# A change to a kernel

A Trainium2 kernel in Tile for eight cores. Each change is traced through the code before it is run; then its result is given, and at the end why.

## The inputs

From the reference program:

~~~python
kernel_name = 'mk_xattn_seq_d1_seqx_r2_822750'
~~~

The reference program's inputs, by name, type and shape, before any split over the cores:

~~~text
x: bfloat16 [16, 512, 512]
ctx_1024: bfloat16 [16, 512, 512]
mask_Bx1xSxS2_fk1: bfloat16 [16, 1, 512, 512]
L0_xattn_Wq: bfloat16 [512, 1024]
L0_xattn_bq: bfloat16 [1024]
L0_xattn_Wk: bfloat16 [512, 1024]
L0_xattn_bk: bfloat16 [1024]
L0_xattn_Wv: bfloat16 [512, 1024]
L0_xattn_bv: bfloat16 [1024]
L0_xattn_Wo: bfloat16 [1024, 512]
L0_xattn_bo: bfloat16 [512]
L0_xattn_gamma: bfloat16 [512]
L0_xattn_beta: bfloat16 [512]
~~~

## The kernel

This version passes the check below.

~~~python
import concourse.bass as bass
from concourse import mybir
from concourse.libnrt import ArmIdentity
from concourse.replica_groups import get_dma_mask_from_physical
BF = mybir.dt.bfloat16
F32 = mybir.dt.float32
AF = mybir.ActivationFunctionType
ALU = mybir.AluOpType
ET = mybir.EngineType
GROUPS = [list(range(8))]
CORES = ("core_a", "core_b", "hbm")
LN_EPS = 1e-5
def input_shard_spec():
    return {
        "x": (CORES, None, None),
        "ctx_1024": (CORES, None, None),
        "mask_Bx1xSxS2_fk1": (CORES, None, None, None),
    }
def route_to_rank0(arm, cores):
    rank = arm.logical % 8
    root = cores[arm.logical - rank]
    return rank, root.pa, get_dma_mask_from_physical(int(arm), int(root))
def kernel(tc, ins, outs):
    nc = tc.nc
    x, ctx, mask = ins["x"], ins["ctx_1024"], ins["mask_Bx1xSxS2_fk1"]
    w = {k: (ins["L0_xattn_" + k][:] if k[0] in "bg" else ins["L0_xattn_" + k][:, :]) for k in ("Wq", "bq", "Wk", "bk", "Wv", "bv", "Wo", "bo", "gamma", "beta")}
    out = outs[0][:, :, :]
    NB, NP, KT = 2, 8, 4
    from contextlib import ExitStack
    with ExitStack() as es:
        const = es.enter_context(tc.sbuf_pool(name="const", bufs=1))
        work = es.enter_context(tc.sbuf_pool(name="work", bufs=2))
        ps = es.enter_context(tc.tile_pool(name="ps", bufs=2, space=bass.MemoryType.PSUM))
        xT = [const.tile([128, KT, 512], BF, name=f"xT{b}") for b in range(NB)]
        cT = [const.tile([128, KT, 512], BF, name=f"cT{b}") for b in range(NB)]
        mT = [const.tile([128, KT, 512], BF, name=f"mT{b}") for b in range(NB)]
        Wq = const.tile([128, KT, 1024], BF, name="Wq")
        Wk = const.tile([128, KT, 1024], BF, name="Wk")
        Wv = const.tile([128, KT, 1024], BF, name="Wv")
        Wo = const.tile([128, 8, 512], BF, name="Wo")
        bvec = const.tile([24, 128], BF, name="bvec")
        bo = const.tile([1, 512], BF, name="bo")
        gam = const.tile([128, 512], BF, name="gam")
        bet = const.tile([128, 512], BF, name="bet")
        xr = const.tile([128, 4, 512], BF, name="xr")
        boB = const.tile([128, 512], BF, name="boB")
        every = [[const.tile([128, 8, 512], BF, name=f"every{b}{t}") for t in range(4)] for b in range(NB)]
        ident = const.tile([128, 128], BF, name="ident")
        ones1 = const.tile([1, 128], BF, name="ones1")
        epsh = const.tile([128, 2], F32, name="epsh")
        bT = const.tile([128, 24], F32, name="bT")
        recips = const.tile([128, NB * NP * 2, 4], F32, name="recips")
        V = [const.tile([128, KT, 2, 66], BF, name=f"V{i}") for i in range(3)]
        def wcols(name, c0, c1):
            return w[name][:, c0:c1].rearrange("(k p) n -> p k n", p=128)
        nc.gpsimd.memset(ident[:], 0.0)
        nc.gpsimd.affine_select(out=ident[:], in_=ident[:], compare_op=ALU.not_equal, fill=1.0, base=0,
                                pattern=[[-1, 128]], channel_multiplier=1)
        nc.gpsimd.memset(ones1[:], 1.0)
        for v in V:
            nc.gpsimd.memset(v[:, :, :, 64:65], 1.0)
        nc.sync.dma_start_transpose(xT[0][:], x[0])
        nc.scalar.dma_start(out=Wq[:, :, 0:256], in_=wcols("Wq", 0, 256))
        nc.sync.dma_start_transpose(cT[0][:], ctx[0])
        nc.scalar.dma_start(out=Wk[:, :, 0:256], in_=wcols("Wk", 0, 256))
        for i, n in enumerate(("bq", "bk", "bv")):
            nc.gpsimd.dma_start(out=bvec[8 * i:8 * i + 8, :], in_=w[n].rearrange("(t p) -> t p", p=128))
        nc.scalar.dma_start(out=Wv[:, :, 0:256], in_=wcols("Wv", 0, 256))
        nc.sync.dma_start_transpose(mT[0][:], mask[0, 0])
        for n, t in (("Wq", Wq), ("Wk", Wk), ("Wv", Wv)):
            nc.sync.dma_start(out=t[:, :, 256:1024], in_=wcols(n, 256, 1024))
        nc.sync.dma_start_transpose(xT[1][:], x[1])
        nc.sync.dma_start_transpose(cT[1][:], ctx[1])
        nc.sync.dma_start_transpose(mT[1][:], mask[1, 0])
        nc.sync.dma_start(out=bo[:], in_=w["bo"].unsqueeze(0))
        nc.sync.dma_start(out=Wo[:], in_=w["Wo"].rearrange("(k p) n -> p k n", p=128))
        nc.sync.dma_start(out=xr[:], in_=x[0].rearrange("(t p) n -> p t n", p=128))
        nc.sync.dma_start(out=boB[:], in_=w["bo"].partition_broadcast(128))
        nc.sync.dma_start(out=gam[:], in_=w["gamma"].partition_broadcast(128))
        nc.sync.dma_start(out=bet[:], in_=w["beta"].partition_broadcast(128))
        if True:
            st = {}
            def biases():
                p = ps.tile([128, 24], BF, name="pj")
                nc.tensor.transpose(p[:], bvec[:], ident[0:24, 0:24])
                nc.vector.tensor_copy(bT[:], p[:])
            def proj(i, W, src, col, name):
                b, hp = divmod(i, NP)
                p = ps.tile([128, 512], F32, name="pj")
                for k in range(KT):
                    nc.tensor.matmul(p[:], W[:, k, hp * 128:hp * 128 + 128], src[b][:, k, :],
                                     start=(k == 0), stop=(k == KT - 1))
                st[name, i] = (p, col + hp)
            def proj_evict(i, name):
                p, col = st.pop((name, i))
                t = work.tile([128, 512], BF, name=name)
                nc.scalar.activation(t[:], p[:], AF.Identity, bias=bT[:, col:col + 1])
                st[name + "T", i] = t
            def vproj(i):
                b, hp = divmod(i, NP)
                p = ps.tile([128, KT, 128], F32, name="pj")
                for r in range(KT):
                    for k in range(KT):
                        nc.tensor.matmul(p[:, r, :], cT[b][:, k, r * 128:r * 128 + 128],
                                         Wv[:, k, hp * 128:hp * 128 + 128], start=(k == 0), stop=(k == KT - 1))
                st["v", i] = p
            def v_evict(i):
                p = st.pop(("v", i))
                nc.scalar.copy(V[i % 3][:, :, :, 0:64], p[:].rearrange("p r (h d) -> p r h d", h=2))
            def scores(i, kts):
                q, k_ = st["qT", i], st["kT", i]
                for kt in kts:
                    s = ps.tile([128, 2, 512], F32, name="sc")
                    for h in range(2):
                        r = slice(h * 64, h * 64 + 64)
                        nc.tensor.matmul(s[:, h, :], k_[r, kt * 128:kt * 128 + 128], q[r, :], start=True, stop=True)
                    st["s", i, kt] = s
            def masked(i, kts):
                b = i // NP
                m = work.tile([128, 2, 2, 512], F32, name="msk")
                for j, kt in enumerate(kts):
                    s = st.pop(("s", i, kt))
                    nc.vector.tensor_tensor(m[:, j], s[:], mT[b][:, kt, :].unsqueeze(1).to_broadcast([128, 2, 512]),
                                            ALU.mult)
                st["m", i, kts[0]] = m
            def expo(i, kts):
                if kts[0] == 0:
                    st["P", i] = work.tile([128, KT, 2, 512], BF, name="P")
                m = st.pop(("m", i, kts[0]))
                nc.scalar.activation(st["P", i][:, kts[0]:kts[0] + 2], m[:], AF.Exp, scale=0.125)
            def av(i, h):
                P, v = st["P", i], V[i % 3]
                a = ps.tile([128, 4, 65], F32, name="av")
                for t in range(4):
                    for k in range(KT):
                        nc.tensor.matmul(a[:, t, :], P[:, k, h, t * 128:t * 128 + 128], v[:, k, h, 0:65],
                                         start=(k == 0), stop=(k == KT - 1))
                st["a", i, h] = a
            def norm(i, h):
                a = st.pop(("a", i, h))
                if h == 0:
                    st["c", i] = work.tile([128, 4, 128], BF, name="c")
                r = recips[:, 2 * i + h, :]
                nc.vector.reciprocal(r, a[:, :, 64])
                nc.vector.tensor_tensor(st["c", i][:, :, h * 64:h * 64 + 64], a[:, :, 0:64],
                                        r.unsqueeze(2).to_broadcast([128, 4, 64]), ALU.mult)
            N = NB * NP
            def ctxT(i):
                c = st.pop(("c", i))
                p = ps.tile([128, 4, 128], BF, name="pj" if i + 1 < N else "av")
                for t in range(4):
                    nc.tensor.transpose(p[:, t, :], c[:, t, :], ident[:])
                st["ct", i] = p
            def ctxT_evict(i):
                b, hp = divmod(i, NP)
                if hp == 0:
                    st["CT", b] = work.tile([128, NP, 512], BF, name="CT")
                p = st.pop(("ct", i))
                nc.scalar.activation(st["CT", b][:, hp, :], p[:].rearrange("p t q -> p (t q)"), AF.Identity,
                                     bias=bT[:, 16 + hp:17 + hp])
            def outp(t):
                p = ps.tile([128, 512], F32, name="pj")
                for k in range(NP):
                    nc.tensor.matmul(p[:], st["CT", 0][:, k, t * 128:t * 128 + 128], Wo[:, k, :],
                                     start=(k == 0), stop=(k == NP - 1))
                xb = work.tile([128, 512], F32, name="xb")
                nc.gpsimd.tensor_tensor(xb[:], xr[:, t, :], boB[:], ALU.add)
                y = work.tile([128, 512], F32, name="y")
                nc.vector.tensor_tensor(y[:], p[:], xb[:], ALU.add)
                st["y", 0, t] = y[:]
            def outp_head(t, p):
                for k in range(KT):
                    nc.tensor.matmul(p[:, k * 128:k * 128 + 128], xT[1][:, k, t * 128:t * 128 + 128], ident[:],
                                     start=(k == 0), stop=False, skip_group_check=True)
                nc.tensor.matmul(p, ones1[:], bo[:], start=False, stop=False, skip_group_check=True)
                for k in range(NP - 1):
                    nc.tensor.matmul(p, st["CT", 1][:, k, t * 128:t * 128 + 128], Wo[:, k, :], start=False, stop=False,
                                     skip_group_check=True)
                st["y", 1, t] = p
            def outp_tail(t):
                k = NP - 1
                nc.tensor.matmul(st["y", 1, t], st["CT", 1][:, k, t * 128:t * 128 + 128], Wo[:, k, :], start=False,
                                 stop=True, skip_group_check=True)
            def ln_stats(b, t):
                y = st["y", b, t]
                bs = work.tile([128, 6], F32, name="bs")
                nc.vector.bn_stats(bs[:], y)
                mv = work.tile([128, 2], F32, name="mv", bufs=4)
                nc.vector.bn_aggr(mv[:], bs[:])
                rs = work.tile([128, 3], F32, name="rs", bufs=4)
                nc.gpsimd.tensor_scalar(rs[:, 0:1], mv[:, 1:2], LN_EPS, None, ALU.add)
                nc.gpsimd.tensor_tensor(rs[:, 1:2], rs[:, 0:1], epsh[:, 0:1], ALU.pow)
                nc.gpsimd.tensor_scalar(rs[:, 2:3], mv[:, 0:1], rs[:, 1:2], -1.0, ALU.mult, ALU.mult)
                st["rs", b, t] = rs
            def ln_out(b, t):
                rs = st.pop(("rs", b, t))
                z = work.tile([128, 512], BF, name="z")
                nc.scalar.activation(z[:], st.pop(("y", b, t)), AF.Identity, bias=rs[:, 2:3], scale=rs[:, 1:2])
                z2 = work.tile([128, 512], BF, name="z2")
                o = work.tile([128, 512], BF, name="o", bufs=4)
                eng = nc.gpsimd if b == 0 else nc.vector
                eng.tensor_tensor(z2[:], z[:], gam[:], ALU.mult)
                eng.tensor_tensor(o[:], z2[:], bet[:], ALU.add)
                st["f", b, t] = o
            cores = {}
            for j in range(128):
                cores[ArmIdentity(j, n=128).logical] = ArmIdentity(j, n=128)
            def exchange(b, t):
                mine, e, recv = st.pop(("f", b, t)), every[b][t], cc.sems[b * 4 + t]
                dst = out.rearrange("(r two) (t p) f -> two t p r f", two=2, p=128)[b, t]
                for arm in tc.SwitchCoreId([ET.Pool, ET.SP], n=128):
                    rank, root, mask = route_to_rank0(arm, cores)
                    if rank:
                        cc.remote_dma(e[:, rank, :], mine[:], remote_sem=recv, pid=root.pnc, routing_id=root.rid,
                                      dma_engine_mask=mask)
                    else:
                        if (b, t) == (0, 0):
                            cc.wait_entry_barrier(synchronizes=[])
                        incs = sum(route_to_rank0(cores[arm.logical + r], cores)[2].bit_count() for r in range(1, 8))
                        nc.sync.dma_start(out=dst[:, 0], in_=mine[:])
                        cc.wait_inc(recv, incs, acquire=[e[:]])
                        nc.sync.dma_start(out=dst[:, 1:8], in_=e[:, 1:8])
            nc.vector.memset(epsh[:], -0.5)
            warm = work.tile([128, 1], F32, name="warm")
            nc.scalar.activation(warm[:], epsh[:, 0:1], AF.Exp)
            biases()
            N = NB * NP
            proj(0, Wq, xT, 0, "q"); proj(0, Wk, cT, 8, "k")
            proj_evict(0, "q"); proj_evict(0, "k")
            vproj(0); v_evict(0)
            lo, hi = (0, 1), (2, 3)
            cc = None
            for i in range(N):
                b, hp = divmod(i, NP)
                nxt = i + 1 < N
                if i == 6:
                    cc = es.enter_context(tc.collective(replica_groups=GROUPS, sems=8,
                                                        shared_outs=[e[:] for row in every for e in row]))
                scores(i, lo)
                masked(i, lo)
                if nxt:
                    proj(i + 1, Wq, xT, 0, "q"); proj_evict(i + 1, "q")
                if i >= 1:
                    av(i - 1, 0); norm(i - 1, 0); av(i - 1, 1); norm(i - 1, 1)
                expo(i, lo)
                if b == 1 and hp in (2, 3, 5, 6):
                    t = (2, 3, 5, 6).index(hp)
                    ln_stats(0, t); ln_out(0, t); exchange(0, t)
                if not nxt:
                    ctxT(i - 1); ctxT_evict(i - 1)
                scores(i, hi)
                masked(i, hi)
                if nxt:
                    proj(i + 1, Wk, cT, 8, "k"); proj_evict(i + 1, "k")
                    vproj(i + 1); v_evict(i + 1)
                else:
                    for t in range(2):
                        outp_head(t, ps.tile([128, 512], F32, name="pj")[:])
                expo(i, hi)
                if i >= 1 and nxt:
                    ctxT(i - 1); ctxT_evict(i - 1)
                if b == 1 and hp in (1, 2, 4, 5):
                    outp((1, 2, 4, 5).index(hp))
            i = N - 1
            o2 = ps.tile([128, 2, 512], F32, name="sc")
            for t in range(2):
                outp_head(2 + t, o2[:, t, :])
            for h in range(2):
                av(i, h); norm(i, h)
            ctxT(i); ctxT_evict(i)
            for t in range(4):
                outp_tail(t)
                ln_stats(1, t)
                if t:
                    ln_out(1, t - 1); exchange(1, t - 1)
            ln_out(1, 3); exchange(1, 3)
~~~

## The check

Each version is built for the chip and then run in the instruction-level simulator with its race detector on. The run must end, and the outputs must be finite and agree with the reference within bounds. A version can fail by a data race, a semaphore race, a deadlock, NaN or inf, wrong values, a read of memory that it has not written, or a refusal by the build. The simulator fills memory that was never written with NaN and refuses most reads of bytes that still belong to an earlier tile. Tile gives a tile its slot at its first write; tiles of one tag take their slots in the order in which the code first writes them, while other ready work may be reordered; a deadlock over slots is found when the kernel is built.

## Change 1, to the kernel above

~~~diff
--- before.py
+++ after.py
@@ -42,30 +42,35 @@
         bo = const.tile([1, 512], BF, name="bo")
         gam = const.tile([128, 512], BF, name="gam")
         bet = const.tile([128, 512], BF, name="bet")
+        boB = const.tile([128, 512], BF, name="boB")
         xr = const.tile([128, 4, 512], BF, name="xr")
-        boB = const.tile([128, 512], BF, name="boB")
-        every = [[const.tile([128, 8, 512], BF, name=f"every{b}{t}") for t in range(4)] for b in range(NB)]
+        every = [const.tile([128, 7, 512], BF, name=f"every{t}") for t in range(4)]
         ident = const.tile([128, 128], BF, name="ident")
         ones1 = const.tile([1, 128], BF, name="ones1")
         epsh = const.tile([128, 2], F32, name="epsh")
         bT = const.tile([128, 24], F32, name="bT")
-        recips = const.tile([128, NB * NP * 2, 4], F32, name="recips")
-        V = [const.tile([128, KT, 2, 66], BF, name=f"V{i}") for i in range(3)]
+        recips = const.tile([128, 128], F32, name="recips")
+        V1 = [const.tile([128, KT, 2, 66], BF, name=f"V1_{i}") for i in range(NP)]
+        V0 = [const.tile([128, KT, 2, 66], BF, name=f"V0_{i}") for i in range(3)]
         def wcols(name, c0, c1):
             return w[name][:, c0:c1].rearrange("(k p) n -> p k n", p=128)
+        def rows(t):
+            return t.rearrange("(t p) n -> p t n", p=128)
         nc.gpsimd.memset(ident[:], 0.0)
         nc.gpsimd.affine_select(out=ident[:], in_=ident[:], compare_op=ALU.not_equal, fill=1.0, base=0,
                                 pattern=[[-1, 128]], channel_multiplier=1)
+        nc.vector.memset(epsh[:], -0.5)
         nc.gpsimd.memset(ones1[:], 1.0)
-        for v in V:
+        for v in V0 + V1:
             nc.gpsimd.memset(v[:, :, :, 64:65], 1.0)
-        nc.sync.dma_start_transpose(xT[0][:], x[0])
+        cr = work.tile([128, 4, 512], BF, name="msk")
+        nc.sync.dma_start(out=xr[:], in_=rows(x[0]))
         nc.scalar.dma_start(out=Wq[:, :, 0:256], in_=wcols("Wq", 0, 256))
-        nc.sync.dma_start_transpose(cT[0][:], ctx[0])
+        nc.sync.dma_start(out=cr[:], in_=rows(ctx[0]))
         nc.scalar.dma_start(out=Wk[:, :, 0:256], in_=wcols("Wk", 0, 256))
         for i, n in enumerate(("bq", "bk", "bv")):
             nc.gpsimd.dma_start(out=bvec[8 * i:8 * i + 8, :], in_=w[n].rearrange("(t p) -> t p", p=128))
-        nc.scalar.dma_start(out=Wv[:, :, 0:256], in_=wcols("Wv", 0, 256))
+        nc.sync.dma_start(out=Wv[:, :, 0:256], in_=wcols("Wv", 0, 256))
         nc.sync.dma_start_transpose(mT[0][:], mask[0, 0])
         for n, t in (("Wq", Wq), ("Wk", Wk), ("Wv", Wv)):
             nc.sync.dma_start(out=t[:, :, 256:1024], in_=wcols(n, 256, 1024))
@@ -74,113 +79,125 @@
         nc.sync.dma_start_transpose(mT[1][:], mask[1, 0])
         nc.sync.dma_start(out=bo[:], in_=w["bo"].unsqueeze(0))
         nc.sync.dma_start(out=Wo[:], in_=w["Wo"].rearrange("(k p) n -> p k n", p=128))
-        nc.sync.dma_start(out=xr[:], in_=x[0].rearrange("(t p) n -> p t n", p=128))
         nc.sync.dma_start(out=boB[:], in_=w["bo"].partition_broadcast(128))
         nc.sync.dma_start(out=gam[:], in_=w["gamma"].partition_broadcast(128))
         nc.sync.dma_start(out=bet[:], in_=w["beta"].partition_broadcast(128))
         if True:
             st = {}
+            def warm_up():
+                t = work.tile([128, 1], F32, name="warm")
+                nc.scalar.activation(t[:], epsh[:, 0:1], AF.Exp)
+                z = work.tile([128, 512], BF, name="z")
+                nc.vector.memset(z[:], 0.0)
+                p = ps.tile([128, 2, 512], F32, name="sc")
+                for j in range(9):
+                    nc.tensor.matmul(p[:, j % 2, :], z[:, 0:128], z[:], start=True, stop=True)
             def biases():
                 p = ps.tile([128, 24], BF, name="pj")
                 nc.tensor.transpose(p[:], bvec[:], ident[0:24, 0:24])
                 nc.vector.tensor_copy(bT[:], p[:])
-            def proj(i, W, src, col, name):
-                b, hp = divmod(i, NP)
+            def flip(src, dst, eng):
+                for k in range(KT):
+                    p = ps.tile([128, 4, 128], BF, name="pj" if k % 2 else "av")
+                    for t in range(4):
+                        nc.tensor.transpose(p[:, t, :], src[:, t, k * 128:k * 128 + 128], ident[:])
+                    if k % 2:
+                        nc.scalar.copy(dst[:, k, :], p[:].rearrange("p t q -> p (t q)"))
+                    else:
+                        nc.vector.tensor_copy(dst[:, k, :], p[:].rearrange("p t q -> p (t q)"))
+            def proj(b, hp, name):
+                W, src, col = (Wq, xT, 0) if name == "q" else (Wk, cT, 8)
                 p = ps.tile([128, 512], F32, name="pj")
                 for k in range(KT):
                     nc.tensor.matmul(p[:], W[:, k, hp * 128:hp * 128 + 128], src[b][:, k, :],
                                      start=(k == 0), stop=(k == KT - 1))
-                st[name, i] = (p, col + hp)
-            def proj_evict(i, name):
-                p, col = st.pop((name, i))
-                t = work.tile([128, 512], BF, name=name)
-                nc.scalar.activation(t[:], p[:], AF.Identity, bias=bT[:, col:col + 1])
-                st[name + "T", i] = t
-            def vproj(i):
-                b, hp = divmod(i, NP)
+                t = work.tile([128, 512], BF, name=f"{name}{b}", bufs=2 if b == 0 else NP)
+                nc.scalar.activation(t[:], p[:], AF.Identity, bias=bT[:, col + hp:col + hp + 1])
+                st[name, b, hp] = t
+            def vproj(b, hp):
                 p = ps.tile([128, KT, 128], F32, name="pj")
                 for r in range(KT):
                     for k in range(KT):
                         nc.tensor.matmul(p[:, r, :], cT[b][:, k, r * 128:r * 128 + 128],
                                          Wv[:, k, hp * 128:hp * 128 + 128], start=(k == 0), stop=(k == KT - 1))
-                st["v", i] = p
-            def v_evict(i):
-                p = st.pop(("v", i))
-                nc.scalar.copy(V[i % 3][:, :, :, 0:64], p[:].rearrange("p r (h d) -> p r h d", h=2))
-            def scores(i, kts):
-                q, k_ = st["qT", i], st["kT", i]
-                for kt in kts:
+                v = V0[hp % 3] if b == 0 else V1[hp]
+                nc.scalar.copy(v[:, :, :, 0:64], p[:].rearrange("p r (h d) -> p r h d", h=2))
+                st["v", b, hp] = v
+            def qkv(b, hp):
+                proj(b, hp, "q"); proj(b, hp, "k"); vproj(b, hp)
+            def scores(u, half):
+                b, hp, q0, nq = u
+                q, k_ = st["q", b, hp], st["k", b, hp]
+                kn = 512 // nq
+                nch = KT // kn
+                if half == 0:
+                    st["P", u] = work.tile([128, nch, 2, 512], BF, name="P")
+                m = work.tile([128, 2, 2, 512], F32, name="msk")
+                for j in range(2):
+                    ch = half * 2 + j
                     s = ps.tile([128, 2, 512], F32, name="sc")
-                    for h in range(2):
-                        r = slice(h * 64, h * 64 + 64)
-                        nc.tensor.matmul(s[:, h, :], k_[r, kt * 128:kt * 128 + 128], q[r, :], start=True, stop=True)
-                    st["s", i, kt] = s
-            def masked(i, kts):
-                b = i // NP
-                m = work.tile([128, 2, 2, 512], F32, name="msk")
-                for j, kt in enumerate(kts):
-                    s = st.pop(("s", i, kt))
-                    nc.vector.tensor_tensor(m[:, j], s[:], mT[b][:, kt, :].unsqueeze(1).to_broadcast([128, 2, 512]),
+                    for kk in range(kn):
+                        kt = ch * kn + kk
+                        for h in range(2):
+                            r = slice(h * 64, h * 64 + 64)
+                            nc.tensor.matmul(s[:, h, kk * nq:kk * nq + nq], k_[r, kt * 128:kt * 128 + 128],
+                                             q[r, q0:q0 + nq], start=True, stop=True)
+                    mk = mT[b][:, ch * kn:ch * kn + kn, q0:q0 + nq]
+                    nc.vector.tensor_tensor(m[:, j].rearrange("p h (k q) -> p h k q", k=kn),
+                                            s[:].rearrange("p h (k q) -> p h k q", k=kn),
+                                            mk.unsqueeze(1).to_broadcast([128, 2, kn, nq]), ALU.mult)
+                nc.scalar.activation(st["P", u][:, half * 2:half * 2 + 2], m[:], AF.Exp, scale=0.125)
+            def attend(u):
+                b, hp, q0, nq = u
+                kn, nt = 512 // nq, nq // 128
+                P, v = st.pop(("P", u)), st["v", b, hp]
+                c = work.tile([128, nt, 128], BF, name="c")
+                hs = [(0,), (1,)] if nt == 4 else [(0, 1)]
+                for grp in hs:
+                    ng = len(grp)
+                    a = ps.tile([128, ng, nt, 65], F32, name="av")
+                    for g, h in enumerate(grp):
+                        for t in range(nt):
+                            for k in range(KT):
+                                off = (k % kn) * nq + t * 128
+                                nc.tensor.matmul(a[:, g, t, :], P[:, k // kn, h, off:off + 128], v[:, k, h, 0:65],
+                                                 start=(k == 0), stop=(k == KT - 1))
+                    r0 = st.get("nrec", 0)
+                    st["nrec"] = r0 + 4
+                    r = recips[:, r0:r0 + 4].rearrange("p (g t) -> p g t", g=ng)
+                    nc.vector.reciprocal(r, a[:, :, :, 64])
+                    o = c[:, :, grp[0] * 64:grp[0] * 64 + 64 * ng].rearrange("p t (g d) -> p g t d", g=ng)
+                    nc.vector.tensor_tensor(o, a[:, :, :, 0:64], r.unsqueeze(3).to_broadcast([128, ng, nt, 64]),
                                             ALU.mult)
-                st["m", i, kts[0]] = m
-            def expo(i, kts):
-                if kts[0] == 0:
-                    st["P", i] = work.tile([128, KT, 2, 512], BF, name="P")
-                m = st.pop(("m", i, kts[0]))
-                nc.scalar.activation(st["P", i][:, kts[0]:kts[0] + 2], m[:], AF.Exp, scale=0.125)
-            def av(i, h):
-                P, v = st["P", i], V[i % 3]
-                a = ps.tile([128, 4, 65], F32, name="av")
-                for t in range(4):
+                if (b, q0) not in st:
+                    st[b, q0] = work.tile([128, NP, nq], BF, name=f"CT{b}", bufs=1 if b == 0 else 2)
+                p = ps.tile([128, nt, 128], BF, name="av" if u == units[-1] else "pj")
+                for t in range(nt):
+                    nc.tensor.transpose(p[:, t, :], c[:, t, :], ident[:])
+                nc.scalar.activation(st[b, q0][:, hp, :], p[:].rearrange("p t q -> p (t q)"), AF.Identity,
+                                     bias=bT[:, 16 + hp:17 + hp])
+            def ctx_tile(b, t, k):
+                if b == 0:
+                    return st[0, 0][:, k, t * 128:t * 128 + 128]
+                return st[1, (t // 2) * 256][:, k, (t % 2) * 128:(t % 2) * 128 + 128]
+            def outp(b, t, p=None, ks=range(NP), via_pe=False):
+                if p is None:
+                    p = ps.tile([128, 512], F32, name="pj")[:]
+                if via_pe and 0 in ks:
                     for k in range(KT):
-                        nc.tensor.matmul(a[:, t, :], P[:, k, h, t * 128:t * 128 + 128], v[:, k, h, 0:65],
-                                         start=(k == 0), stop=(k == KT - 1))
-                st["a", i, h] = a
-            def norm(i, h):
-                a = st.pop(("a", i, h))
-                if h == 0:
-                    st["c", i] = work.tile([128, 4, 128], BF, name="c")
-                r = recips[:, 2 * i + h, :]
-                nc.vector.reciprocal(r, a[:, :, 64])
-                nc.vector.tensor_tensor(st["c", i][:, :, h * 64:h * 64 + 64], a[:, :, 0:64],
-                                        r.unsqueeze(2).to_broadcast([128, 4, 64]), ALU.mult)
-            N = NB * NP
-            def ctxT(i):
-                c = st.pop(("c", i))
-                p = ps.tile([128, 4, 128], BF, name="pj" if i + 1 < N else "av")
-                for t in range(4):
-                    nc.tensor.transpose(p[:, t, :], c[:, t, :], ident[:])
-                st["ct", i] = p
-            def ctxT_evict(i):
-                b, hp = divmod(i, NP)
-                if hp == 0:
-                    st["CT", b] = work.tile([128, NP, 512], BF, name="CT")
-                p = st.pop(("ct", i))
-                nc.scalar.activation(st["CT", b][:, hp, :], p[:].rearrange("p t q -> p (t q)"), AF.Identity,
-                                     bias=bT[:, 16 + hp:17 + hp])
-            def outp(t):
-                p = ps.tile([128, 512], F32, name="pj")
-                for k in range(NP):
-                    nc.tensor.matmul(p[:], st["CT", 0][:, k, t * 128:t * 128 + 128], Wo[:, k, :],
-                                     start=(k == 0), stop=(k == NP - 1))
-                xb = work.tile([128, 512], F32, name="xb")
-                nc.gpsimd.tensor_tensor(xb[:], xr[:, t, :], boB[:], ALU.add)
-                y = work.tile([128, 512], F32, name="y")
-                nc.vector.tensor_tensor(y[:], p[:], xb[:], ALU.add)
-                st["y", 0, t] = y[:]
-            def outp_head(t, p):
-                for k in range(KT):
-                    nc.tensor.matmul(p[:, k * 128:k * 128 + 128], xT[1][:, k, t * 128:t * 128 + 128], ident[:],
-                                     start=(k == 0), stop=False, skip_group_check=True)
-                nc.tensor.matmul(p, ones1[:], bo[:], start=False, stop=False, skip_group_check=True)
-                for k in range(NP - 1):
-                    nc.tensor.matmul(p, st["CT", 1][:, k, t * 128:t * 128 + 128], Wo[:, k, :], start=False, stop=False,
-                                     skip_group_check=True)
-                st["y", 1, t] = p
-            def outp_tail(t):
-                k = NP - 1
-                nc.tensor.matmul(st["y", 1, t], st["CT", 1][:, k, t * 128:t * 128 + 128], Wo[:, k, :], start=False,
-                                 stop=True, skip_group_check=True)
+                        nc.tensor.matmul(p[:, k * 128:k * 128 + 128], xT[b][:, k, t * 128:t * 128 + 128], ident[:],
+                                         start=(k == 0), stop=False, skip_group_check=True)
+                    nc.tensor.matmul(p, ones1[:], bo[:], start=False, stop=False, skip_group_check=True)
+                for k in ks:
+                    nc.tensor.matmul(p, ctx_tile(b, t, k), Wo[:, k, :], start=(k == 0 and not via_pe),
+                                     stop=(k == NP - 1), skip_group_check=True)
+                st["y", b, t] = p
+                if not via_pe:
+                    xb = work.tile([128, 512], F32, name="xb")
+                    nc.gpsimd.tensor_tensor(xb[:], xr[:, t, :], boB[:], ALU.add)
+                    y = work.tile([128, 512], F32, name="y")
+                    nc.vector.tensor_tensor(y[:], p, xb[:], ALU.add)
+                    st["y", b, t] = y[:]
             def ln_stats(b, t):
                 y = st["y", b, t]
                 bs = work.tile([128, 6], F32, name="bs")
@@ -192,13 +209,12 @@
                 nc.gpsimd.tensor_tensor(rs[:, 1:2], rs[:, 0:1], epsh[:, 0:1], ALU.pow)
                 nc.gpsimd.tensor_scalar(rs[:, 2:3], mv[:, 0:1], rs[:, 1:2], -1.0, ALU.mult, ALU.mult)
                 st["rs", b, t] = rs
-            def ln_out(b, t):
+            def ln_out(b, t, eng):
                 rs = st.pop(("rs", b, t))
                 z = work.tile([128, 512], BF, name="z")
                 nc.scalar.activation(z[:], st.pop(("y", b, t)), AF.Identity, bias=rs[:, 2:3], scale=rs[:, 1:2])
                 z2 = work.tile([128, 512], BF, name="z2")
-                o = work.tile([128, 512], BF, name="o", bufs=4)
-                eng = nc.gpsimd if b == 0 else nc.vector
+                o = work.tile([128, 512], BF, name="o", bufs=3)
                 eng.tensor_tensor(z2[:], z[:], gam[:], ALU.mult)
                 eng.tensor_tensor(o[:], z2[:], bet[:], ALU.add)
                 st["f", b, t] = o
@@ -206,71 +222,75 @@
             for j in range(128):
                 cores[ArmIdentity(j, n=128).logical] = ArmIdentity(j, n=128)
             def exchange(b, t):
-                mine, e, recv = st.pop(("f", b, t)), every[b][t], cc.sems[b * 4 + t]
+                mine, e, recv = st.pop(("f", b, t)), every[t], st["cc"].sems[t]
+                cc = st["cc"]
                 dst = out.rearrange("(r two) (t p) f -> two t p r f", two=2, p=128)[b, t]
                 for arm in tc.SwitchCoreId([ET.Pool, ET.SP], n=128):
                     rank, root, mask = route_to_rank0(arm, cores)
                     if rank:
-                        cc.remote_dma(e[:, rank, :], mine[:], remote_sem=recv, pid=root.pnc, routing_id=root.rid,
+                        cc.remote_dma(e[:, rank - 1, :], mine[:], remote_sem=recv, pid=root.pnc, routing_id=root.rid,
                                       dma_engine_mask=mask)
                     else:
-                        if (b, t) == (0, 0):
+                        if t == 0:
                             cc.wait_entry_barrier(synchronizes=[])
                         incs = sum(route_to_rank0(cores[arm.logical + r], cores)[2].bit_count() for r in range(1, 8))
                         nc.sync.dma_start(out=dst[:, 0], in_=mine[:])
                         cc.wait_inc(recv, incs, acquire=[e[:]])
-                        nc.sync.dma_start(out=dst[:, 1:8], in_=e[:, 1:8])
-            nc.vector.memset(epsh[:], -0.5)
-            warm = work.tile([128, 1], F32, name="warm")
-            nc.scalar.activation(warm[:], epsh[:, 0:1], AF.Exp)
+                        nc.sync.dma_start(out=dst[:, 1:8], in_=e[:])
+            def open_exchange():
+                st["ccm"] = tc.collective(replica_groups=GROUPS, sems=4, shared_outs=[e[:] for e in every])
+                st["cc"] = st["ccm"].__enter__()
+            def close_exchange():
+                st["ccm"].__exit__(None, None, None)
+            def finish(b, t, eng):
+                ln_out(b, t, eng)
+                exchange(b, t)
+            units = [(0, hp, 0, 512) for hp in range(NP)]
+            units += [(1, hp, q0, 256) for q0 in (0, 256) for hp in range(NP)]
+            warm_up()
+            flip(xr, xT[0], None)
+            proj(0, 0, "q")
+            flip(cr, cT[0], None)
             biases()
-            N = NB * NP
-            proj(0, Wq, xT, 0, "q"); proj(0, Wk, cT, 8, "k")
-            proj_evict(0, "q"); proj_evict(0, "k")
-            vproj(0); v_evict(0)
-            lo, hi = (0, 1), (2, 3)
-            cc = None
-            for i in range(N):
-                b, hp = divmod(i, NP)
-                nxt = i + 1 < N
+            proj(0, 0, "k")
+            vproj(0, 0)
+            todo = {
+                10: lambda: (outp(0, 0), ln_stats(0, 0)), 11: lambda: finish(0, 0, nc.gpsimd),
+                13: lambda: (outp(0, 1), ln_stats(0, 1)), 14: lambda: finish(0, 1, nc.gpsimd),
+                16: lambda: (outp(0, 2, via_pe=True), ln_stats(0, 2)), 17: lambda: finish(0, 2, nc.gpsimd),
+                18: lambda: (outp(0, 3, via_pe=True), ln_stats(0, 3)),
+                19: lambda: (finish(0, 3, nc.gpsimd), close_exchange()),
+                20: lambda: (outp(1, 0, via_pe=True), ln_stats(1, 0), open_exchange()),
+                21: lambda: finish(1, 0, nc.gpsimd),
+                22: lambda: (outp(1, 1, via_pe=True), ln_stats(1, 1)),
+                23: lambda: finish(1, 1, nc.gpsimd),
+            }
+            N = len(units)
+            for i, u in enumerate(units):
                 if i == 6:
-                    cc = es.enter_context(tc.collective(replica_groups=GROUPS, sems=8,
-                                                        shared_outs=[e[:] for row in every for e in row]))
-                scores(i, lo)
-                masked(i, lo)
-                if nxt:
-                    proj(i + 1, Wq, xT, 0, "q"); proj_evict(i + 1, "q")
-                if i >= 1:
-                    av(i - 1, 0); norm(i - 1, 0); av(i - 1, 1); norm(i - 1, 1)
-                expo(i, lo)
-                if b == 1 and hp in (2, 3, 5, 6):
-                    t = (2, 3, 5, 6).index(hp)
-                    ln_stats(0, t); ln_out(0, t); exchange(0, t)
-                if not nxt:
-                    ctxT(i - 1); ctxT_evict(i - 1)
-                scores(i, hi)
-                masked(i, hi)
-                if nxt:
-                    proj(i + 1, Wk, cT, 8, "k"); proj_evict(i + 1, "k")
-                    vproj(i + 1); v_evict(i + 1)
-                else:
-                    for t in range(2):
-                        outp_head(t, ps.tile([128, 512], F32, name="pj")[:])
-                expo(i, hi)
-                if i >= 1 and nxt:
-                    ctxT(i - 1); ctxT_evict(i - 1)
-                if b == 1 and hp in (1, 2, 4, 5):
-                    outp((1, 2, 4, 5).index(hp))
-            i = N - 1
-            o2 = ps.tile([128, 2, 512], F32, name="sc")
+                    open_exchange()
+                scores(u, 0)
+                if i < 7:
+                    proj(0, i + 1, "q")
+                elif i < 15:
+                    proj(1, i - 7, "q")
+                if i:
+                    attend(units[i - 1])
+                if u[3] == 512:
+                    scores(u, 1)
+                if i < 7:
+                    proj(0, i + 1, "k"); vproj(0, i + 1)
+                elif i < 15:
+                    proj(1, i - 7, "k"); vproj(1, i - 7)
+                if i in todo:
+                    todo[i]()
+            o2 = [ps.tile([128, 512], F32, name="pj") for t in range(2)]
             for t in range(2):
-                outp_head(2 + t, o2[:, t, :])
-            for h in range(2):
-                av(i, h); norm(i, h)
-            ctxT(i); ctxT_evict(i)
-            for t in range(4):
-                outp_tail(t)
-                ln_stats(1, t)
-                if t:
-                    ln_out(1, t - 1); exchange(1, t - 1)
-            ln_out(1, 3); exchange(1, 3)
+                outp(1, 2 + t, o2[t][:], range(NP - 1), True)
+            attend(units[-1])
+            for t in (2, 3):
+                outp(1, t, o2[t - 2][:], (NP - 1,), True)
+            ln_stats(1, 2); ln_stats(1, 3)
+            finish(1, 2, nc.vector)
+            finish(1, 3, nc.vector)
+            close_exchange()
~~~

### Trace

1. Hunks in diff order.
 - Const tiles: `every` becomes four `[128,7,512]`; `recips` is `[128,128]`; `V` splits into `V1` (8) and `V0` (3).
 - The `epsh` memset moves up. `cr` is new, under tag `msk`. `xr` and `cr` load plainly instead of transposed into `xT[0]` and `cT[0]`. The first `Wv` columns move to the sync queue.
 - New `warm_up` (tags `warm`, `z`, `sc`) and `flip` (tags `av`, `pj`).
 - `proj` absorbs `proj_evict`, `vproj` absorbs `v_evict`, and `scores`/`attend` work on units `(b,hp,q0,nq)`.
 - `outp` gains `via_pe`; `o` drops to 3 buffers.
 - `exchange` indexes `every[t]`, slot `rank - 1`, `sems[t]`, with two collectives opened by hand.
 - The driver has 24 units and a `todo` table, and the start-up calls are reordered.

2. PSUM and SBUF space. `pj` takes 2 banks, `sc` 2×2, and `av` 2 (4·65·4 = 1040 B), so 8 of 8 banks. In SBUF, `every` falls from 65536 to 28672 B per partition, while `q1`/`k1` add 16384 and the eight extra V tiles 8448. Net growth is negative or small, so no sum is needed.

3. `recips` indices. Batch 0 has 8 units × 2 groups × 4 = 64 columns, and batch 1 has 16 × 1 × 4 = 64. The last `r0` is 124, and 124+4 = 128 fits. The view `p (g t)` gives (1,4) or (2,2), matching `a[:, :, :, 64]`.

4. Half-width units. With nq=256, kn=2 and nch=2, `scores(u, 0)` runs ch 0 and 1, hence kt 0..3, and fills `P[:, 0:2]`, all of P. `attend` reads `P[:, k // kn, h, off]`; for k=3, t=1 that is chunk 1, offset 256+128 = 384, up to 512. The writer put kt=3 at `kk*nq` = 256 of chunk 1, so the addresses agree. The multiply has three free dims per operand (h, k, q), and only `s` lies in PSUM, within the one PSUM input that the Trainium skill allows VectorE.

5. Row tiles in one bank? `k_[r, ...]` starts at partitions 0 and 64, which are two row tiles, and the PSUM page warns about different row tiles on one bank. Head h writes `s[:, h, ...]`, 512 fp32 apart, so each head keeps its own bank. The second kk with `start=True` clears bits but leaves the first kk's data, as the skill states.

6. `via_pe` accumulation. Only k=0 of the identity matmuls has `start=(k == 0)`. Slices 1..3 find clear bits and overwrite, then `ones1`·`bo` adds over all 512 columns and the `Wo` products follow with start False. In the tail call ks is `(NP - 1,)`, `0 in ks` is false, and one matmul with stop joins the same `p`. Partial sums survive.

7. Slots of `pj`. At i=16 `attend` takes one slot and `outp(0,2)` holds the other until `finish` at 17; the `attend` at 17 uses the first. At the end `o2` holds both, and the last unit's transpose uses `av` through `u == units[-1]`. No cycle shows there. `P` needs two slots and has two. `cr` takes one `msk` slot and is released after `flip(cr, ...)`.

8. V and q/k lifetimes. At i=0 `vproj(0,1)` writes `V0[1]`; at i=2 `vproj(0,3)` writes `V0[0]`, last read by `attend(units[0])` at i=1. Batch 1 has eight tiles each for q, k and v, kept through both q0 passes. Unit 8 reads `st["q",1,0]`, made at i=7.

9. Collectives. `every[t]` is reused for batch 1 after `close_exchange` at 19 and `open_exchange` at 20, with slots 0..6 for ranks 1..7 and the root reading all of `e`. Could a batch-1 send land before the root's output DMA has read the batch-0 rows? The second opening names the same tiles in `shared_outs`, and the root waits on the entry barrier again at t=0. The inside of the collective is not printed, so nothing is decided either way here.

10. Start-up order, first write against first read. The driver's lines are:
 `warm_up()`, `flip(xr, xT[0], None)`, `proj(0, 0, "q")`, `flip(cr, cT[0], None)`, `biases()`, `proj(0, 0, "k")`, `vproj(0, 0)`.
 `flip` fills all four k slices of `xT[0]`: k=0 and 2 through VectorE and `av`, k=1 and 3 through ScalarE and `pj`. The `xT` operand is therefore complete before `proj`. `Wq[:, :, 0:256]` comes from the scalar queue. Those operands close.

11. What else does `proj(0, 0, "q")` read? It now contains the eviction: `nc.scalar.activation(t[:], p[:], AF.Identity, bias=bT[:, col + hp:col + hp + 1])`. With name "q", col=0 and hp=0, so it reads `bT[:, 0:1]`. Who has written `bT` by then? Its only writer is `nc.vector.tensor_copy(bT[:], p[:])` in `biases()`, called two lines later, after the second `flip`. The earlier memsets touch `ident`, `epsh`, `ones1`, `z` and the V ones columns, not `bT`. In the old kernel `biases()` preceded every `proj_evict`; the new order puts one eviction ahead of it.

12. Could scheduling rescue it? Dependences follow the traced order: the activation precedes the copy, so the pair is write-after-read, and the copy must wait for the activation. No schedule consistent with the code gives the bias column its value first. `bT` also gets its slot only at its first write, so the read meets a tile that holds nothing yet. If bytes were read they would be NaN fill, and NaN bias would spoil the q of head 0 on every core; the read itself comes earlier.

13. Remaining start-up places. `proj(0,0,"k")` reads column 8 after `biases()`, so it is fed. `epsh` is written before `warm_up` reads it, and `z` is memset before its matmuls. `exchange` reads `st["cc"].sems[t]` after `open_exchange` at i=6.

14. Weighing. The collective's reuse of `every` rests on unseen lines and is at most possible. The read of `bT[:, 0:1]` before its only write is certain on every schedule and falls in the first projection, before any exchange. The forecast is a read of never-written memory, whether met at build or at the ScalarE activation; NaN downstream would be its consequence.

Verdict before the run: it reads memory that it has not written, or goes out of bounds (chance of passing: 4 in 100).

### Result

The version read memory that it had not written, or went out of bounds.

~~~text
concourse.bass_interp.WorkerFailure: Worker process crashed during simulation: 1 (exit code 1), 2 (exit code 1), 3 (exit code 1), 4 (exit code 1), 5 (exit code 1), 6 (exit code 1), 7 (exit code 1), 8 (exit code 1)
Worker 1 raised RuntimeError: Attempt to read data for sbuf tensor bT_126 (id: 29) accessed memory that's uninitialized
(The other workers' errors are in this exception's `raised`, and on stderr.)
~~~

## Trying a fix

Step 11 found this fault: the uninitialized `bT_126` in worker 1's message is the bias tile that `proj(0, 0, "q")` reads as `bT[:, 0:1]` before `biases()` writes it. A repair can call `biases()` ahead of that projection; `proj` and `flip` can stay as changed.

~~~diff
--- before.py
+++ after.py
@@ -250,7 +250,7 @@
             warm_up()
             flip(xr, xT[0], None)
+            biases()
             proj(0, 0, "q")
             flip(cr, cT[0], None)
-            biases()
             proj(0, 0, "k")
             vproj(0, 0)
~~~

With `biases()` first, the copy into all 24 columns of `bT` precedes every activation that reads one, and `bvec` and `ident` are written earlier still. The extra `pj` tile is evicted at once, so the two slots keep turning and no space is added. The remaining risk is what the crash hid: the second collective's reuse of `every` and its four semaphores. The kernel already builds, so a pass is more likely than not. Chance of passing: 80 in 100.

The patched version failed with a semaphore race.

~~~text
concourse.bass_interp.WorkerRaceCondition: Worker process crashed during simulation: 1 (exit code 1), 2 (exit code 1), 3 (exit code 1), 4 (exit code 1), 5 (exit code 1), 6 (exit code 1), 7 (exit code 1), 8 (exit code 1)
Worker 1 raised bass_rust.SemaphoreRace: core 6 (I-2563) increments semaphore 255:monotonic_255 from 16 to 18 and is ordered neither after Pool (I-5215)'s wait for it >= 16 nor after core 0 (I-819) (incremented it to 2), core 3 (I-819) (incremented it to 4), core 7 (I-819) (incremented it to 6), core 6 (I-819) (incremented it to 8), core 2 (I-819) (incremented it to 10), core 1 (I-819) (incremented it to 12), core 4 (I-819) (incremented it to 14), core 5 (I-819) (incremented it to 16), which that wait counted: on hardware it may land first and be what that wait saw instead.
(The other workers' errors are in this exception's `raised`, and on stderr.)
~~~

### A second try, on top of the first

The first fault is gone; one that it hid now shows. Pool I-5215 on the core that worker 1 runs waits for semaphore 255 >= 16, which counted eight increments of 2 made by I-819, likely the ready signals of the opening at i=6. Core 6's I-2563 takes it to 18, likely the signal of the opening at i=20. Nothing tells core 6 that a peer has passed its first wait: data flows only to the root, and nothing returns. Its second signal could replace another core's first. The change set this off by reopening to reuse `every`. A repair needs a return path or one opening; one opening is chosen, with own buffers and semaphores for batch 1. The room comes from shared q/k/V tiles and fewer spare slots.

~~~diff
--- before.py
+++ after.py
@@ -45,5 +45,5 @@
         boB = const.tile([128, 512], BF, name="boB")
         xr = const.tile([128, 4, 512], BF, name="xr")
-        every = [const.tile([128, 7, 512], BF, name=f"every{t}") for t in range(4)]
+        every = [[const.tile([128, 7, 512], BF, name=f"every{b}{t}") for t in range(4)] for b in range(NB)]
         ident = const.tile([128, 128], BF, name="ident")
         ones1 = const.tile([1, 128], BF, name="ones1")
@@ -52,5 +52,4 @@
         recips = const.tile([128, 128], F32, name="recips")
         V1 = [const.tile([128, KT, 2, 66], BF, name=f"V1_{i}") for i in range(NP)]
-        V0 = [const.tile([128, KT, 2, 66], BF, name=f"V0_{i}") for i in range(3)]
         def wcols(name, c0, c1):
             return w[name][:, c0:c1].rearrange("(k p) n -> p k n", p=128)
@@ -62,5 +61,5 @@
         nc.vector.memset(epsh[:], -0.5)
         nc.gpsimd.memset(ones1[:], 1.0)
-        for v in V0 + V1:
+        for v in V1:
             nc.gpsimd.memset(v[:, :, :, 64:65], 1.0)
         cr = work.tile([128, 4, 512], BF, name="msk")
@@ -112,5 +111,5 @@
                     nc.tensor.matmul(p[:], W[:, k, hp * 128:hp * 128 + 128], src[b][:, k, :],
                                      start=(k == 0), stop=(k == KT - 1))
-                t = work.tile([128, 512], BF, name=f"{name}{b}", bufs=2 if b == 0 else NP)
+                t = work.tile([128, 512], BF, name=name, bufs=NP)
                 nc.scalar.activation(t[:], p[:], AF.Identity, bias=bT[:, col + hp:col + hp + 1])
                 st[name, b, hp] = t
@@ -121,5 +120,5 @@
                         nc.tensor.matmul(p[:, r, :], cT[b][:, k, r * 128:r * 128 + 128],
                                          Wv[:, k, hp * 128:hp * 128 + 128], start=(k == 0), stop=(k == KT - 1))
-                v = V0[hp % 3] if b == 0 else V1[hp]
+                v = V1[hp]
                 nc.scalar.copy(v[:, :, :, 0:64], p[:].rearrange("p r (h d) -> p r h d", h=2))
                 st["v", b, hp] = v
@@ -194,7 +193,7 @@
                 st["y", b, t] = p
                 if not via_pe:
-                    xb = work.tile([128, 512], F32, name="xb")
+                    xb = work.tile([128, 512], F32, name="xb", bufs=1)
                     nc.gpsimd.tensor_tensor(xb[:], xr[:, t, :], boB[:], ALU.add)
-                    y = work.tile([128, 512], F32, name="y")
+                    y = work.tile([128, 512], F32, name="y", bufs=1)
                     nc.vector.tensor_tensor(y[:], p, xb[:], ALU.add)
                     st["y", b, t] = y[:]
@@ -214,6 +213,6 @@
                 z = work.tile([128, 512], BF, name="z")
                 nc.scalar.activation(z[:], st.pop(("y", b, t)), AF.Identity, bias=rs[:, 2:3], scale=rs[:, 1:2])
-                z2 = work.tile([128, 512], BF, name="z2")
-                o = work.tile([128, 512], BF, name="o", bufs=3)
+                z2 = work.tile([128, 512], BF, name="z2", bufs=1)
+                o = work.tile([128, 512], BF, name="o", bufs=2)
                 eng.tensor_tensor(z2[:], z[:], gam[:], ALU.mult)
                 eng.tensor_tensor(o[:], z2[:], bet[:], ALU.add)
@@ -223,5 +222,5 @@
                 cores[ArmIdentity(j, n=128).logical] = ArmIdentity(j, n=128)
             def exchange(b, t):
-                mine, e, recv = st.pop(("f", b, t)), every[t], st["cc"].sems[t]
+                mine, e, recv = st.pop(("f", b, t)), every[b][t], st["cc"].sems[b * 4 + t]
                 cc = st["cc"]
                 dst = out.rearrange("(r two) (t p) f -> two t p r f", two=2, p=128)[b, t]
@@ -232,5 +231,5 @@
                                       dma_engine_mask=mask)
                     else:
-                        if t == 0:
+                        if (b, t) == (0, 0):
                             cc.wait_entry_barrier(synchronizes=[])
                         incs = sum(route_to_rank0(cores[arm.logical + r], cores)[2].bit_count() for r in range(1, 8))
@@ -239,5 +238,6 @@
                         nc.sync.dma_start(out=dst[:, 1:8], in_=e[:])
             def open_exchange():
-                st["ccm"] = tc.collective(replica_groups=GROUPS, sems=4, shared_outs=[e[:] for e in every])
+                st["ccm"] = tc.collective(replica_groups=GROUPS, sems=8,
+                                          shared_outs=[e[:] for row in every for e in row])
                 st["cc"] = st["ccm"].__enter__()
             def close_exchange():
@@ -260,6 +260,6 @@
                 16: lambda: (outp(0, 2, via_pe=True), ln_stats(0, 2)), 17: lambda: finish(0, 2, nc.gpsimd),
                 18: lambda: (outp(0, 3, via_pe=True), ln_stats(0, 3)),
-                19: lambda: (finish(0, 3, nc.gpsimd), close_exchange()),
-                20: lambda: (outp(1, 0, via_pe=True), ln_stats(1, 0), open_exchange()),
+                19: lambda: finish(0, 3, nc.gpsimd),
+                20: lambda: (outp(1, 0, via_pe=True), ln_stats(1, 0)),
                 21: lambda: finish(1, 0, nc.gpsimd),
                 22: lambda: (outp(1, 1, via_pe=True), ln_stats(1, 1)),
~~~

With one opening, each core signals ready once, so semaphore 255 gains no increment past 16, and no row of `every` is written twice. The new buffers add 28672 bytes per partition; the merged and trimmed tiles return 13408, for about 209920 of roughly 212992, so space is the main risk. Each shared q, k or V tile has its last batch-0 reader at least five units before its rewrite. The single-slot tiles are used in turn. Chance of passing: 80 in 100.

The patched version passed the check.

The runs confirm that moving `biases()` clears the read and that one opening clears the semaphore race; the patched version was not run on a chip. Both faults are cured. It gives up the reuse of `every`, the `V0` tiles and spare slots; no trim was tested alone. "a return path or one opening" is too narrow: a separate semaphore for the second ready signals would serve too. The roles of I-819 and I-2563 are guesses. "The extra `pj` tile" was only moved.

## Why change 1 failed

Two rules decide. The check's text forbids a read of unwritten memory, and dependences follow the order of the code, so a write placed after its reader cannot feed it. A chip would be harmed too: ScalarE computes `func(scale * in + bias)`, so the q of the first head pair (hp 0) for batch 0 would take whatever SBUF held in that column.

The second rule concerns a wait for at least a count. By the message, core 6's I-2563 has neither order towards the Pool wait I-5215. The kernel before the change opened one collective for all eight exchanges and had no second round of signals.

The trace in hindsight. Step 11 decided the first fault. Step 12's ordering is consistent with the message, but one detail is too narrow: `bT[:, 0:1]` is the bias of all 128 rows of head pair 0, which `scores` splits into two heads of 64, so the q of heads 0 and 1 would be spoiled, not of head 0 alone.

Step 9 looked at the right place, the second opening, and asked only whether batch-1 data could overtake the root's output DMA. The first failing run crashed at the start-up read and settled nothing there; the run after the first try showed a race on the semaphore count instead. Step 14 called the reuse "at most possible"; the reopening that made it was a second fault. The runs do not settle whether the rows themselves could have been overwritten early, since the patched version reuses none of them.

To carry over. When a change merges an eviction into the routine that produces its input and reorders the start-up calls, check for each operand of the merged instruction, the bias column included, that its writer is called earlier. When it opens a collective a second time, check also what orders each core's second signal after its peers' first waits, or after the signals that those waits counted, where both rounds use one semaphore.
